# A change to a kernel

A Trainium2 kernel in Tile. Each change is traced through the code before it is run; then its result is given, and at the end why.

## The inputs

From the reference program:

~~~python
kernel_name = 'mk_decoder_postln_d4_seqx_r8_6f4fea'
~~~

The reference program's inputs, by name, type and shape:

~~~text
x: float32 [16, 128, 256]
ctx_2048: float32 [16, 128, 256]
mask_BxSxS2_ff0: float32 [16, 128, 128]
L0_attn_Wq: float32 [256, 2048]
L0_attn_Wk: float32 [256, 2048]
L0_attn_Wv: float32 [256, 2048]
L0_attn_Wa: float32 [256, 16]
L0_attn_ba: float32 [16]
L0_attn_Wb: float32 [256, 16]
L0_attn_bb: float32 [16]
L0_attn_Wg: float32 [256, 2048]
L0_attn_Wo: float32 [2048, 256]
L0_attn_qconv_w: float32 [2048, 1, 4]
L0_attn_qconv_b: float32 [2048]
L0_attn_kconv_w: float32 [2048, 1, 4]
L0_attn_kconv_b: float32 [2048]
L0_attn_vconv_w: float32 [2048, 1, 4]
L0_attn_vconv_b: float32 [2048]
L0_attn_ln_g: float32 [128]
L0_attn_ln_b: float32 [128]
L0_xattn_Wq: float32 [256, 256]
L0_xattn_bq: float32 [256]
L0_xattn_Wk: float32 [256, 256]
L0_xattn_bk: float32 [256]
L0_xattn_Wv: float32 [256, 256]
L0_xattn_bv: float32 [256]
L0_ffn_ln_gamma: float32 [256]
L0_ffn_ln_beta: float32 [256]
L0_ffn_spline_bases: float32 [64, 4, 16]
L0_ffn_spline_slopes: float32 [64, 4, 16]
L0_ffn_output_scale: float32 [64]
L1_attn_W_Q: float32 [16, 256, 16]
L1_attn_W_K: float32 [16, 256, 16]
L1_attn_W_V: float32 [16, 256, 16]
L1_attn_W_G: float32 [256, 256]
L1_attn_W_O: float32 [256, 256]
L1_attn_gn_weight: float32 [256]
L1_attn_gn_bias: float32 [256]
L1_xattn_wq: float32 [256, 256]
L1_xattn_bq: float32 [256]
L1_xattn_wkv: float32 [512, 256]
L1_xattn_bkv: float32 [512]
L1_xattn_wp: float32 [256, 256]
L1_xattn_bp: float32 [256]
L1_ffn_wq_gate: int32 [704, 256]
L1_ffn_s_gate: float32 [704]
L1_ffn_wq_up: int32 [704, 256]
L1_ffn_s_up: float32 [704]
L1_ffn_wq_down: int32 [256, 704]
L1_ffn_s_down: float32 [256]
L2_attn_w_q_down: float32 [192, 256]
L2_attn_q_norm_w: float32 [192]
L2_attn_w_q_up: float32 [3072, 192]
L2_attn_w_kv_down: float32 [128, 256]
L2_attn_kv_norm_w: float32 [64]
L2_attn_w_kv_up: float32 [4096, 64]
L2_attn_w_o: float32 [256, 2048]
L2_ffn_W_g: float32 [1024, 256]
L2_ffn_W_u: float32 [1024, 256]
L2_ffn_W_d: float32 [256, 1024]
L3_attn_W_in: float32 [8512, 256]
L3_attn_conv_w: float32 [4352, 1, 4]
L3_attn_conv_b: float32 [4352]
L3_attn_dt_bias: float32 [64]
L3_attn_A_log: float32 [64]
L3_attn_D_param: float32 [64]
L3_attn_norm_w: float32 [4096]
L3_attn_W_out: float32 [256, 4096]
L3_xattn_gamma: float32 []
L3_ffn_W1: float32 [1024, 256]
L3_ffn_B1: float32 [1024]
L3_ffn_W2: float32 [256, 1024]
L3_ffn_B2: float32 [256]
~~~

## The kernel

This version passes the check below. Parts that the changes do not touch are left out, as marked.

~~~python
import math
from contextlib import ExitStack
import numpy as np
import concourse.bacc as bacc
import concourse.bass as bass
import concourse.tile as tile
from concourse import bass_isa, mybir
from concourse.bass_utils import run_bass_kernel_spmd
F32 = mybir.dt.float32
BF16 = mybir.dt.bfloat16
I32 = mybir.dt.int32
AF = mybir.ActivationFunctionType
ALU = mybir.AluOpType
AX = mybir.AxisListType
PSUM = bass.MemoryType.PSUM
NB = 16
S = 128
D = 256
NG = 4
# ... lines 20 to 26 stand in the diff
    def add(self, name, a):
        self.at[name] = (self.n, self.n + a.shape[-1])
        self.n += a.shape[-1]
        self.parts.append(a)
    def array(self):
        return np.ascontiguousarray(np.concatenate(self.parts, axis=-1))
def _per_partition(a, width=128):
    a = np.asarray(a)
    n = a.shape[0]
    chunks = -(-n // width)
    if chunks * width != n:
        pad = np.zeros((chunks * width - n,) + a.shape[1:], a.dtype)
        a = np.concatenate([a, pad], axis=0)
# ... lines 40 to 42 left out
def _constants():
    f = np.float32
    p = np.arange(128)[:, None]
    t = np.arange(128)[None, :]
    c = {}
    c["ident"] = (p == t).astype(f)
    c["tri_le"] = (p <= t).astype(f)
    c["tri_gt"] = (p > t).astype(f)
    c["tri_s"] = (p <= t).astype(f) / f(128.0)
    p32, t32 = p % 32, np.arange(32)[None, :]
    lv = [((p32 >> l) % 2 == 0) & ((t32 >> l) == (p32 >> l) + 1) for l in range(5)]
    c["levels"] = np.concatenate([m.astype(f) for m in lv], axis=1)
    c["ident32"] = (p32 == t32).astype(f)
# ... lines 56 to 61 stand in the diff
    c["iota17"] = np.broadcast_to(np.arange(17, dtype=f), (128, 17))
    c["neghalf"] = np.full((128, 4), -0.5, f)
    gam = (1.0 - np.exp(np.linspace(np.log(1.0 / 32), np.log(1.0 / 64), 16))).astype(f)
    dm = (t - p)[None].astype(np.float64)
    dec = np.where(dm >= 0, gam.astype(np.float64)[:, None, None] ** np.maximum(dm, 0), 0.0)
    dec = dec.reshape(4, 4, 128, 128).transpose(2, 1, 0, 3)
    c["ret_decay"] = dec.reshape(128, 2048).astype(f)
    xscale = (np.arange(0, 16, 2, dtype=f) + f(6.4)) / f(22.4)
    pos = np.arange(128, dtype=f)
    scale = (xscale.astype(np.float64)[None, :] ** (pos[:, None].astype(np.float64) / 64)).astype(f)
    inv = (1.0 / 10000.0 ** (np.arange(8, dtype=np.float64) / 8)).astype(f)
    ang = (pos[:, None] * inv[None, :]).astype(f).astype(np.float64)
    sgn = np.tile(np.array([-1.0, 1.0]), 8)[None, :]
    def terms(sc):
        return (
            np.repeat(np.cos(ang) * sc, 2, axis=1).T,
            (np.repeat(np.sin(ang) * sc, 2, axis=1) * sgn).T,
        )
    cq, sq = terms(scale.astype(np.float64))
    ck, sk = terms(1.0 / scale.astype(np.float64))
    c["xpos_q"] = np.tile(np.concatenate([cq, sq], axis=0), (4, 1)).astype(f)
    c["xpos_kc"] = np.tile(ck, (8, 1)).astype(f)
    c["xpos_ks"] = np.tile(sk, (8, 1)).astype(f)
    inv = (1.0 / 500000.0 ** (np.arange(0, 64, 2, dtype=np.float64) / 64)).astype(f)
    ang = (pos[:, None] * inv[None, :]).astype(f).astype(np.float64)
    sgn = np.tile(np.array([-1.0, 1.0]), 32)[None, :]
    co = np.repeat(np.cos(ang), 2, axis=1)
    si = np.repeat(np.sin(ang), 2, axis=1) * sgn
    one = np.ones((64, 128))
    c["rope_ce"] = np.concatenate([one, co.T], axis=0).astype(f)
    c["rope_co"] = np.concatenate([co.T, one], axis=0).astype(f)
    c["rope_sT"] = np.tile(si.T, (2, 1)).astype(f)
    c["rope_c"] = co.astype(f)
    c["rope_s"] = si.astype(f)
    return c
def _swap(a, axis):
    n = a.shape[axis]
    return np.take(a, np.arange(n) ^ 1, axis=axis)
def _layout(i):
# ... lines 101 to 105 left out
    d["ctxT"] = i["ctx_2048"].reshape(NB * S, D).T
    d["mask"] = i["mask_BxSxS2_ff0"]
    ctx = i["ctx_2048"]
    tok = np.arange(S)
    par = (tok // 16) % 2
    eo = np.zeros((S, NB, 2, D), np.float32)
    for e in range(2):
        eo[par == e, :, e, :] = ctx.transpose(1, 0, 2)[par == e]
    d["ctx_eo"] = eo.reshape(S, -1)
    e1 = eo.copy()
# ... lines 116 to 118 left out
    vp = np.zeros((2, 128, NB, 8, 32), np.float32)
    cv = ctx.transpose(2, 0, 1).reshape(2, 128, NB, 8, 16)
    vp[:, :, :, 0::2, :16] = cv[:, :, :, 0::2]
    vp[:, :, :, 1::2, 16:] = cv[:, :, :, 1::2]
    d["ctx_vp"] = vp.transpose(1, 2, 0, 3, 4).reshape(128, -1)
    rows, cols, consts = Packer(), Packer(), Packer()
    def row(name, a):
        rows.add(name, np.asarray(a).reshape(-1))
    def col(name, a, width=128):
        cols.add(name, _per_partition(a, width))
    w = np.stack([i["L0_attn_W" + n].reshape(D, 16, 128) for n in "kqvg"], axis=2)
    d["s0_w"] = w.reshape(D, 16 * 512)
    d["s0_wab"] = cat([i["L0_attn_Wa"], i["L0_attn_Wb"]], axis=1)
    d["s0_wo"] = i["L0_attn_Wo"]
    row("s0_bab", cat([i["L0_attn_ba"], i["L0_attn_bb"]]))
    for n in "kqv":
        col("s0_cw" + n, i[f"L0_attn_{n}conv_w"][:, 0, :])
    for n in "kqv":
        col("s0_cb" + n, i[f"L0_attn_{n}conv_b"])
    col("s0_lng", i["L0_attn_ln_g"])
    col("s0_lnb", i["L0_attn_ln_b"])
    d["s1_w"] = cat([i["L0_xattn_W" + n].T for n in "qkv"], axis=1)
    col("s1_bq", i["L0_xattn_bq"])
    col("s1_bk", i["L0_xattn_bk"])
    row("s1_bv", i["L0_xattn_bv"])
    row("s2_g", i["L0_ffn_ln_gamma"])
    row("s2_b", i["L0_ffn_ln_beta"])
    d["s2_sl"] = i["L0_ffn_spline_slopes"].reshape(256, 16)
    d["s2_tbl"] = cat(
# ... lines 148 to 152 left out
        axis=1,
    )
    def heads(wt, second):
        both = cat([wt, second], axis=2)
        return both.transpose(1, 0, 2).reshape(D, 512)
    wq, wk = i["L1_attn_W_Q"], i["L1_attn_W_K"]
    d["s3_wqk"] = cat(
        [heads(wq, _swap(wq, 2)), heads(wk, wk), heads(_swap(wk, 2), _swap(wk, 2))], axis=1
    )
    d["s3_wvg"] = cat(
        [i["L1_attn_W_V"].transpose(1, 0, 2).reshape(D, D), i["L1_attn_W_G"]], axis=1
    )
    d["s3_wo"] = i["L1_attn_W_O"]
    row("s3_gw", i["L1_attn_gn_weight"])
    row("s3_gb", i["L1_attn_gn_bias"])
# ... lines 168 to 170 left out
    col("s4_bq", i["L1_xattn_bq"])
    col("s4_bk", i["L1_xattn_bkv"][:256])
    row("s4_bv", i["L1_xattn_bkv"][256:])
    row("s4_bp", i["L1_xattn_bp"])
    d["s5_wgu"] = np.stack([i["L1_ffn_wq_gate"].T, i["L1_ffn_wq_up"].T], axis=1)
    d["s5_wd"] = i["L1_ffn_wq_down"].T
    col("s5_sg", i["L1_ffn_s_gate"])
    col("s5_su", i["L1_ffn_s_up"])
    row("s5_sd", i["L1_ffn_s_down"])
    kvd = i["L2_attn_w_kv_down"].T
    d["s6_wd"] = cat([i["L2_attn_w_q_down"].T, kvd, _swap(kvd[:, 64:], 1)], axis=1)
# ... lines 182 to 188 left out
    col("s6_qn", i["L2_attn_q_norm_w"])
    kn, one = i["L2_attn_kv_norm_w"], np.ones(64, np.float32)
    col("s6_kn", np.stack([cat([kn, one]), cat([one, kn]), cat([kn, kn])], axis=1))
    d["s8_wgu"] = np.stack([i["L2_ffn_W_g"].T, i["L2_ffn_W_u"].T], axis=1)
    d["s8_wd"] = i["L2_ffn_W_d"].T
    win = i["L3_attn_W_in"].T
    zx = np.stack([win[:, :4096].reshape(D, 32, 128), win[:, 4096:8192].reshape(D, 32, 128)], axis=2)
# ... lines 196 to 198 left out
    col("s9_cw", i["L3_attn_conv_w"][:, 0, :])
    col("s9_cb", i["L3_attn_conv_b"])
    col("s9_d", np.repeat(i["L3_attn_D_param"], 64))
    col("s9_nw", i["L3_attn_norm_w"])
    row("s9_dtb", i["L3_attn_dt_bias"])
    row("s9_al", i["L3_attn_A_log"])
    row("s10_gamma", i["L3_xattn_gamma"])
    d["s11_w1"] = i["L3_ffn_W1"].T
    d["s11_w2"] = i["L3_ffn_W2"].T
    row("s11_b1", i["L3_ffn_B1"])
    row("s11_b2", i["L3_ffn_B2"])
# ... lines 210 to 214 left out
    d = {k: np.ascontiguousarray(v) for k, v in d.items()}
    return d, {"rows": rows.at, "cols": cols.at, "consts": consts.at}
def bc(ap, *shape):
    return ap.to_broadcast(list(shape))
def in_flight(units, n, gap=1):
    active, units, since, more = [], iter(units), gap, True
    while active or more:
        if more and since >= gap and len(active) < n:
            u = next(units, None)
            if u is None:
                more = False
            else:
                active.append(u)
# ... lines 228 to 233 stand in the diff
    def __getattr__(self, name):
        f = getattr(self.of, name)
        if name in ("tensor", "vector", "scalar", "gpsimd"):
            return Ordered(self.tc, f)
        if name == "sync":
            return f
        return lambda *a, **k: self.tc.keep_in_program_order(f(*a, **k))
class Decoder:
    def __init__(self, ctx, nc, tc, aps, out, at, stages):
        self.nc, self.tc, self.a, self.out, self.at = nc, tc, aps, out, at
        self.stages = stages
        self.base = ctx.enter_context(tc.tile_pool(name="base", bufs=1))
        self.small = ctx.enter_context(tc.tile_pool(name="small", bufs=4))
        self.setup()
    def ps(self, *shape, dtype=F32):
        return self._bank(self.psA, "A", shape, dtype)
    def pt(self, *shape, dtype=F32):
        return self._bank(self.psB, "B", shape, dtype)
# ... lines 252 to 263 left out
    def sm(self, *shape, tag, bufs=None):
        return self.small.tile([128, *shape], F32, tag=tag, name=tag, bufs=bufs)
    def row(self, name):
        lo, hi = self.at["rows"][name]
        return self.rows[:, lo:hi]
    def col(self, name):
        lo, hi = self.at["cols"][name]
        return self.cols[:, lo:hi]
    def const(self, pool, name, engine=None):
        lo, hi = self.at["consts"][name]
        t = pool.tile([128, hi - lo], F32, tag="c_" + name, name="c_" + name)
        (engine or self.nc.sync).dma_start(t, self.a["consts"][:, lo:hi])
        return t
    def setup(self):
        nc, base = self.nc, self.base
        self.ident = self.const(base, "ident")
        self.X = base.tile([128, NB, D], F32, name="X")
        xv = self.a["x"].rearrange("b s d -> s b d")
        for g in range(NG):
            nc.sync.dma_start(self.X[:, 4 * g : 4 * g + 4, :], xv[:, 4 * g : 4 * g + 4, :])
        self.xT = base.tile([128, 2, NB * S], F32, name="xT")
        n = self.a["rows"].shape[1]
        self.rows = base.tile([128, n], F32, name="rows")
        nc.gpsimd.dma_start(self.rows, self.a["rows"].to_broadcast([128, n]))
        n = self.a["cols"].shape[1]
        self.cols = base.tile([128, n], F32, name="cols")
# ... lines 290 to 295 stand in the diff
        nc.vector.memset(self.ones, 1.0)
    def rsqrt(self, out, var, eps, n, scale=None):
        nc = self.nc
        ve = self.sm(4, tag="rs_ve")[:, :n]
        if scale is None:
            nc.gpsimd.tensor_scalar(ve, var, eps, None, ALU.add)
        else:
            nc.gpsimd.tensor_scalar(ve, var, scale, eps, ALU.mult, ALU.add)
        nc.gpsimd.tensor_tensor(out, ve, self.neghalf[:, :n], ALU.pow)
    def moments(self, srcs, eps, tag):
        nc = self.nc
        n = len(srcs)
        mv = self.sm(4, 2, tag=tag + "_mv")
        sts = []
        for s in srcs:
            sts.append(self.sm(6, tag=tag + "_st", bufs=8))
# ... lines 312 to 314 left out
        rstd = self.sm(4, tag=tag + "_rs")
        self.rsqrt(rstd[:, :n], mv[:, :n, 1], eps, n)
        return mv, rstd
    def load_transposed(self, g):
        nc = self.nc
        for half in range(2):
            b0 = 4 * g + 2 * half
            p = self.pt(2, 2, 128)
            for b in range(2):
                for k in range(2):
                    nc.tensor.transpose(
                        p[:, b, k, :], self.X[:, b0 + b, 128 * k : 128 * k + 128], self.ident
                    )
            nc.scalar.copy(
# ... lines 329 to 342 stand in the diff
                self.X[:, 4 * g : 4 * g + 4, :],
            )
        else:
            self.load_transposed(g)
    def xTs(self, k, b, n=1):
        return self.xT[:, k, b * S : (b + n) * S]
    def mm(self, out, lhsT, rhs, k=0, n=1):
        self.nc.tensor.matmul(out, lhsT=lhsT, rhs=rhs, start=(k == 0), stop=(k == n - 1))
    def run(self):
        nc, tc = self.nc, self.tc
        sides = ("left", "right")
        names = list(self.stages)
# ... lines 355 to 360 left out
        for j, n in enumerate(names):
# ... lines 362 to 364 left out
            with (
                tc.tile_pool(name=f"k{n}", bufs=2, side=sides[n % 2]) as wk,
                tc.tile_pool(name=f"psA{n}", bufs=BANKS.get(n, (5, 3))[0], space=PSUM) as self.psA,
                tc.tile_pool(name=f"psB{n}", bufs=BANKS.get(n, (5, 3))[1], space=PSUM) as self.psB,
            ):
                if j == 0:
                    for g in range(NG):
# ... lines 372 to 374 left out
    def w0(self, pool):
        nc = self.nc
        w = {}
        w["tri_le"] = self.const(pool, "tri_le", nc.scalar)
        w["tri_gt"] = self.const(pool, "tri_gt", nc.scalar)
        w["tri_s"] = self.const(pool, "tri_s", nc.scalar)
        w["levels"] = self.const(pool, "levels", nc.scalar)
        w["ident32"] = self.const(pool, "ident32", nc.scalar)
# ... lines 383 to 385 left out
    def conv_silu(self, wk, dst, p, cw, cb, tag, bufs=None):
        nc = self.nc
        acc = wk.tile([128, 4, 128], F32, tag=tag + "_acc", name="acc", bufs=bufs)
        nc.scalar.activation(acc, p, AF.Identity, scale=cw[:, 3:4], bias=cb)
# ... lines 390 to 397 left out
    def s0(self, wk, w, last):
        nc = self.nc
        one = wk.tile([128, 3 * 64 + 3 * 16 + 2], F32, name="half_cols", bufs=1)
        lo = self.at["cols"]["s0_cwk"][0]
        hi = self.at["cols"]["s0_lnb"][1]
        nc.vector.tensor_scalar(one, self.cols[:, lo:hi], 0.5, None, ALU.mult)
# ... lines 404 to 408 left out
        be = wk.tile([128, NB, 16], F32, name="be", bufs=1)
        for g in range(NG):
# ... lines 411 to 414 left out
            nc.vector.tensor_tensor(
                z[:, 4 * g : 4 * g + 4, :], p, bc(self.row("s0_bab").unsqueeze(1), 128, 4, 32), ALU.add
# ... lines 417 to 421 left out
        nc.scalar.activation(tmp, tmp, AF.Exp)
        nc.scalar.activation(tmp, tmp, AF.Ln, bias=1.0)
        nc.vector.scalar_tensor_tensor(la, za, 0.0, tmp, ALU.min, ALU.subtract)
        full = []
        for n in range(2):
# ... lines 427 to 430 left out
            full.append((yf, xf))
        def heads():
            for hp in range(8):
# ... lines 434 to 445 left out
                for g in range(NG):
                    oT = wk.tile([128, 2, 4, 128], F32, tag="oT", name="oT", bufs=3)
                    for hh in range(2):
                        yield self.s0_unit(
                            wk, w, g, 2 * hp + hh, wh[:, :, hh * 512 : hh * 512 + 512],
                            cw, cb, lng, lnb, la, be, wo, oT, full[hh], last,
                        )
        self.nc = Ordered(self.tc, nc)
        in_flight(heads(), 4, 7)
        self.nc = nc
    def s0_unit(self, wk, w, g, h, wh, cw, cb, lng, lnb, la, be, wo, oT, full, last):
        nc = self.nc
        b0 = 4 * g
        quads = [slice(32 * r, 32 * r + 32) for r in range(4)]
        def t4(tag, bufs=2, m=128):
            return wk.tile([128, 4, m], F32, tag=tag, name=tag, bufs=bufs)
        def project(m):
            p = self.ps(4, 128)
            for k in range(2):
                self.mm(p, wh[:, k, 128 * m : 128 * m + 128], self.xTs(k, b0, 4), k, 2)
            return p
# ... lines 467 to 470 left out
        for m in range(6):
            if m < 4:
                p[m] = project(m)
# ... lines 474 to 476 left out
            if m < 3:
                acc[m] = t4("acc", 4)
                nc.scalar.activation(
                    acc[m], p[m], AF.Identity, scale=cw[:, m, h, 3:4], bias=cb[:, m, h : h + 1]
                )
            elif m == 3:
                gT = t4("gT", 4)
                nc.scalar.activation(gT, p[m], AF.Tanh, scale=0.5)
# ... lines 485 to 494 left out
            if m == 2:
                lam, bem = t4("lam"), t4("bem")
                for t, src, tri in ((lam, la, "tri_le"), (bem, be, "tri_s")):
                    nc.gpsimd.tensor_tensor(
                        t,
                        bc(src[:, b0 : b0 + 4, h : h + 1], 128, 4, 128),
                        bc(w[tri].unsqueeze(1), 128, 4, 128),
                        ALU.mult,
                    )
            if m == 3:
# ... lines 505 to 507 left out
                nc.scalar.activation(eb, pd, AF.Exp)
                nc.gpsimd.tensor_tensor(eb, eb, bem, ALU.mult)
            if m == 5:
                pv = self.pt(4, 128)
                for j in range(4):
                    nc.tensor.transpose(pv[:, j, :], vT[:, j, :], self.ident)
                v = t4("v", 4)
                nc.scalar.copy(v, pv)
# ... lines 516 to 552 left out
        for l in range(1, 5):
# ... lines 554 to 568 left out
            else:
                for r, q in enumerate(quads):
                    nc.scalar.copy(yf[q, :, q], py[q])
                for r, q in enumerate(quads[:3]):
                    lo = 32 * (r % 2)
# ... lines 574 to 594 left out
        lo, hi = slice(0, 64), slice(64, 128)
# ... lines 596 to 617 left out
        on = t4("on")
# ... lines 619 to 627 left out
        nc.scalar.activation(ot, p, AF.Identity, scale=lng, bias=lnb)
# ... lines 629 to 646 left out
    def s1(self, wk, w, last):
        nc = self.nc
        for g in range(NG):
# ... lines 650 to 681 left out
            nm = self.sm(4, tag="nm1")
            nc.vector.tensor_reduce(nm, sc, AX.X, ALU.max, negate=True)
            rs = self.sm(4, tag="rs1")
# ... lines 685 to 694 left out
            for half in range(2):
                p = self.pt(2, D)
                for j in range(2):
                    jj = 2 * half + j
# ... lines 699 to 713 left out
    def s2(self, wk, w, last):
# ... lines 715 to 730 left out
        for g in range(NG):
# ... lines 732 to 762 left out
            nc.vector.tensor_tensor(
                ts.rearrange("p b (c t) -> p (b c) t", t=8),
                ts.rearrange("p b (c t) -> p (b c) t", t=8),
                bc(cs.rearrange("p b c -> p (b c)").unsqueeze(2), 128, 32, 8),
                ALU.add,
            )
            best = self.sm(4, tag="best2")
            nc.vector.tensor_reduce(best, ts, AX.X, ALU.max)
            oh = oh_all[:, 4 * g : 4 * g + 4, :]
            nc.vector.tensor_tensor(oh, ts, bc(best.unsqueeze(2), 128, 4, 64), ALU.is_equal)
            nc.gpsimd.tensor_tensor(
                sg.rearrange("p b (t j) -> p (b t) j", j=4),
                xf.rearrange("p b (t j) -> p (b t) j", j=4),
                bc(oh.rearrange("p b t -> p (b t)").unsqueeze(2), 128, 256, 4),
# ... lines 777 to 779 left out
            nc.vector.tensor_reduce(
                xs, sg.rearrange("p b (t j) -> p b j t", j=4), AX.X, ALU.add
# ... lines 782 to 784 left out
            for e, (red, comb) in enumerate(((ALU.min, ALU.add), (ALU.max, ALU.subtract))):
                ext = self.sm(4, tag="ext2")
                nc.vector.tensor_reduce(ext, xs, AX.X, red)
                cand = wk.tile([128, 4, 64], F32, tag="cand2", name="cand2")
                nc.vector.tensor_tensor(cand, oh, bc(ext.unsqueeze(2), 128, 4, 64), ALU.mult)
                nc.vector.tensor_tensor(cand, cand, away, comb)
                m = wk.tile([128, 64], F32, tag="m2", name="m2")
                nc.vector.tensor_reduce(m, cand.rearrange("p b t -> p t b"), AX.X, red)
                nc.vector.tensor_tensor(run[:, e, :], run[:, e, :], m, red)
        p = self.pt(2, 128)
        for e in range(2):
            nc.tensor.transpose(p[:64, e, :], run[:, e, :], self.ident)
        tbl = w["tbl"]
        nc.vector.tensor_reduce(tbl[:, 129:130], p[:64, 0, :], AX.X, ALU.min)
        nc.vector.tensor_reduce(tbl[:, 130:131], p[:64, 1, :], AX.X, ALU.max)
        for g in range(NG):
            oh = oh_all[:, 4 * g : 4 * g + 4, :]
            xs = xs_all[:, 4 * g : 4 * g + 4, :]
            p = self.pt(4, 128)
            for j in range(4):
                nc.tensor.transpose(p[:64, j, :], oh[:, j, :], self.ident)
            ohT = wk.tile([64, 4, 128], F32, tag="ohT2", name="ohT2")
            nc.scalar.copy(ohT, p[:64])
            gt = wk.tile([128, 4, 131], F32, tag="gt2", name="gt2")
            for half in range(2):
                p = self.ps(2, 131)
                for j in range(2):
                    self.mm(p[:, j, :], ohT[:, 2 * half + j, :], tbl[:, :131])
                nc.scalar.copy(gt[:, 2 * half : 2 * half + 2, :], p)
            den = self.sm(4, tag="den2")
            nc.vector.tensor_tensor(den, gt[:, :, 130], gt[:, :, 129], ALU.subtract)
            nc.vector.tensor_scalar(den, den, 1e-8, None, ALU.add)
            nc.vector.reciprocal(den, den)
            u = self.sm(4, 4, tag="u2")
            nc.vector.tensor_tensor(u, xs, bc(gt[:, :, 129:130], 128, 4, 4), ALU.subtract)
            nc.vector.tensor_tensor(u, u, bc(den.unsqueeze(2), 128, 4, 4), ALU.mult)
            nc.vector.tensor_scalar(u, u, 0.0, float(np.float32(1.0 - 1e-6)), ALU.max, ALU.min)
            u16 = self.sm(16, tag="u16")
            nc.vector.tensor_scalar(u16, u.rearrange("p b j -> p (b j)"), 16.0, None, ALU.mult)
            ge = wk.tile([128, 16, 17], F32, tag="ge2", name="ge2")
            nc.vector.tensor_tensor(
                ge, bc(u16.unsqueeze(2), 128, 16, 17), bc(w["iota17"].unsqueeze(1), 128, 16, 17),
                ALU.is_ge,
            )
            gi = self.sm(16, tag="gi2")
            nc.vector.tensor_reduce(gi, ge[:, :, 1:16], AX.X, ALU.add)
# ... lines 831 to 833 left out
            for e in range(2):
# ... lines 835 to 839 left out
                s = self.sm(16, tag=f"sel2{e}")
                nc.vector.tensor_reduce(s, pr.rearrange("p b (j c) -> p (b j) c", c=16), AX.X, ALU.add)
                sel.append(s)
# ... lines 843 to 849 left out
            for j in range(4):
                nc.gpsimd.tensor_tensor(
                    fv[:, j], bc(oh[:, j, :].unsqueeze(2), 128, 64, 4),
                    bc(u[:, j, :].unsqueeze(1), 128, 64, 4), ALU.mult,
# ... lines 854 to 856 left out
            self.finish(g, last)
    def w3(self, pool):
        nc = self.nc
        w = {n: self.const(pool, n, nc.scalar) for n in ("xpos_q", "xpos_kc", "xpos_ks", "ret_decay")}
# ... lines 861 to 867 left out
    def s3(self, wk, w, last):
        nc = self.nc
        dec = w["ret_decay"].rearrange("p (i c t) -> p i c t", i=4, c=4)
        for g in range(NG):
            q = wk.tile([128, 4, 4, 128], F32, tag="q3", name="q3")
            kk = wk.tile([128, 4, 4, 128], F32, tag="k3", name="k3")
            for c in range(4):
                ps = []
                for m in range(3):
                    p = self.ps(4, 128)
                    for k in range(2):
                        lo = m * 512 + c * 128
                        self.mm(p, w["wqk"][:, k, lo : lo + 128], self.xTs(k, 4 * g, 4), k, 2)
                    ps.append(p)
                def tab(n):
                    return bc(w[n].unsqueeze(1), 128, 4, 128)
# ... lines 884 to 886 left out
                nc.vector.tensor_tensor(kk[:, c], ps[2], tab("xpos_ks"), ALU.mult)
                nc.gpsimd.tensor_tensor(kk[:, c], kk[:, c], t, ALU.add)
            for j in range(4):
# ... lines 890 to 894 left out
                nc.scalar.copy(v, p[:, :D])
                gate = wk.tile([128, D], F32, tag="gate3", name="gate3")
                nc.scalar.activation(gate, p[:, D:], AF.Silu)
                banks = [self.ps(4, 128) for _ in range(4)]
                for c in range(4):
                    for i in range(4):
                        r = slice(32 * i, 32 * i + 32)
                        self.mm(banks[i][:, c, :], kk[r, c, j, :], q[r, c, j, :])
                ret = wk.tile([128, 4, 4, 128], F32, tag="ret3", name="ret3")
                for i in range(4):
                    nc.vector.tensor_tensor(ret[:, i], banks[i], dec[:, i], ALU.mult)
                y = self.pt(16, 16)
# ... lines 907 to 910 left out
                mean = self.sm(16, tag="mean3")
                nc.vector.tensor_reduce(mean, y, AX.X, ALU.add)
                nc.vector.tensor_scalar(mean, mean, 1.0 / 16.0, None, ALU.mult)
                yc = wk.tile([128, 16, 16], F32, tag="yc3", name="yc3")
                nc.vector.tensor_tensor(yc, y, bc(mean.unsqueeze(2), 128, 16, 16), ALU.subtract)
                sq = wk.tile([128, 16, 16], F32, tag="sq3", name="sq3")
                nc.gpsimd.tensor_tensor(sq, yc, yc, ALU.mult)
                var = self.sm(16, tag="var3")
                nc.vector.tensor_reduce(var, sq, AX.X, ALU.add)
# ... lines 920 to 923 left out
                nc.gpsimd.tensor_tensor(yc, yc, bc(var.unsqueeze(2), 128, 16, 16), ALU.mult)
                yf = yc.rearrange("p h d -> p (h d)")
                nc.gpsimd.tensor_tensor(yf, yf, self.row("s3_gw"), ALU.mult)
                nc.gpsimd.tensor_tensor(yf, yf, self.row("s3_gb"), ALU.add)
                nc.gpsimd.tensor_tensor(yf, yf, gate, ALU.mult)
                self.project(wk, yf, w["wo"], b, "3")
            self.finish(g, last)
    def project(self, wk, y, wo, b, tag, bias=None):
        nc = self.nc
        p = self.pt(2, 128)
        for k in range(2):
            nc.tensor.transpose(p[:, k, :], y[:, 128 * k : 128 * k + 128], self.ident)
        yT = wk.tile([128, 2, 128], F32, tag="yT" + tag, name="yT")
        nc.scalar.copy(yT, p)
        p = self.pt(D)
        for k in range(2):
            self.mm(p, yT[:, k, :], wo[:, k, :], k, 2)
        nc.vector.tensor_tensor(self.X[:, b, :], p, self.X[:, b, :], ALU.add)
        if bias is not None:
            nc.gpsimd.tensor_tensor(self.X[:, b, :], self.X[:, b, :], bias, ALU.add)
    def qdq(self, wk, dst, src, n, tag):
        nc = self.nc
        s = self.sm(4, tag="qs" + tag)[:, :n]
        rs = self.sm(4, tag="qr" + tag)[:, :n]
        nc.vector.tensor_reduce(s, src, AX.X, ALU.max, apply_absolute_value=True)
        nc.vector.tensor_scalar(s, s, 1.0 / 127.0, 1e-8, ALU.mult, ALU.max)
        nc.vector.reciprocal(rs, s)
        for j in range(n):
# ... lines 952 to 958 stand in the diff
        nc = self.nc
        w = {}
        for n in ("wq", "wp"):
            w[n] = pool.tile([128, 2, D], F32, name=n + "4")
            nc.sync.dma_start(w[n], self.a["s4_" + n].rearrange("(c p) e -> p c e", p=128))
        w["wkv"] = pool.tile([128, 2, 512], F32, name="wkv4")
        nc.sync.dma_start(w["wkv"], self.a["s4_wkv"].rearrange("(k p) c -> p k c", p=128))
        return w
    def s4(self, wk, w, last):
        nc = self.nc
        wT = {}
        for n in ("wq", "wp"):
            self.qdq(wk, w[n], w[n], 2, "w4")
            p = self.pt(2, 2, 128)
            for k in range(2):
                for c in range(2):
# ... lines 975 to 1069 stand in the diff
            p = self.pt(2, 2, 128)
            for j in range(2):
                for k in range(2):
                    nc.tensor.transpose(
                        p[:, k, j, :], src[:, 2 * half + j, 128 * k : 128 * k + 128], self.ident
                    )
            nc.scalar.copy(dst[:, :, 2 * half : 2 * half + 2, :], p)
    HID5 = 704
    def w5(self, pool):
        nc = self.nc
        w = {"gu_i": pool.tile([128, 2, 2, 704], I32, name="gu5i")}
        nc.sync.dma_start(w["gu_i"], self.a["s5_wgu"].rearrange("(k p) m h -> p k m h", p=128))
        w["d_i"] = pool.tile([128, 6, D], I32, name="d5i")
# ... lines 1083 to 1087 left out
    def s5(self, wk, w, last):
# ... lines 1089 to 1094 left out
        for g in range(NG):
            hT = wk.tile([128, 6, 512], F32, tag="h5", name="h5")
            for c in range(6):
                n = 128 if c < 5 else 64
                ps = []
                for m in range(2):
# ... lines 1101 to 1105 left out
                    ps.append(p)
                t = wk.tile([128, 512], F32, tag="t5", name="t5")
                nc.scalar.activation(t[:n], ps[0][:n], AF.Silu, scale=self.col("s5_sg")[:n, c : c + 1])
                nc.vector.scalar_tensor_tensor(
                    hT[:n, c, :], ps[1][:n], self.col("s5_su")[:n, c : c + 1], t[:n], ALU.mult, ALU.mult
                )
            for half in range(2):
                p = self.pt(2, D)
                for j in range(2):
                    for c in range(6):
                        n = 128 if c < 5 else 64
                        lo = (2 * half + j) * 128
                        self.mm(p[:, j, :], hT[:n, c, lo : lo + 128], wd[:n, c, :], c, 6)
                t = wk.tile([128, 2, D], F32, tag="y5", name="y5")
                nc.vector.tensor_tensor(t, p, bc(self.row("s5_sd").unsqueeze(1), 128, 2, D), ALU.mult)
                xs = self.X[:, 4 * g + 2 * half : 4 * g + 2 * half + 2, :]
                nc.gpsimd.tensor_tensor(xs, xs, t, ALU.add)
            self.finish(g, last)
    def w6(self, pool):
        nc = self.nc
        names = ("rope_ce", "rope_co", "rope_sT", "rope_c", "rope_s", "neg_causal")
        w = {n: self.const(pool, n, nc.scalar) for n in names}
# ... lines 1128 to 1130 left out
        for k, r in enumerate((slice(0, 128), slice(128, 192))):
# ... lines 1132 to 1140 left out
    def s6(self, wk, w, last):
# ... lines 1142 to 1146 left out
        keys = [wk.tile([128, NB * S], F32, name=f"keys6_{e}", bufs=1) for e in range(2)]
        ckv = wk.tile([128, NB, 64], F32, name="ckv6", bufs=1)
        qn, kn = self.col("s6_qn"), self.col("s6_kn")
        def latents(b):
# ... lines 1151 to 1154 left out
            ms = self.sm(2, tag="ms6")
# ... lines 1156 to 1161 left out
            rs = self.sm(2, tag="rs6")
            nc.vector.tensor_scalar(ms[:, 1:2], ms[:, 1:2], 3.0, None, ALU.mult)
            self.rsqrt(rs, ms, 1e-6, 2, scale=1.0 / 192.0)
# ... lines 1165 to 1169 left out
            nc.vector.tensor_scalar(t[:, :192], p[:, :192], rs[:, 0:1], None, ALU.mult)
            nc.vector.tensor_scalar(t[:, 256:320], p[:, 192:256], rs[:, 1:2], None, ALU.mult)
            yield
            nc.gpsimd.tensor_copy(ckv[:, b, :], t[:, 256:320])
            pq = self.pt(4, 128)
            nc.tensor.transpose(pq[:, 0, :], t[:, :128], self.ident)
            nc.tensor.transpose(pq[:64, 1, :], t[:, 128:192], self.ident)
            nc.tensor.transpose(pq[:, 2, :], t[:, 256:384], self.ident)
            nc.tensor.transpose(pq[:, 3, :], t[:, 192:320], self.ident)
            ts = slice(b * S, b * S + S)
            nc.scalar.activation(cqT[:, ts], pq[:, 0, :], AF.Copy, scale=qn[:, 0:1])
            nc.scalar.activation(cqT2[:, ts], pq[:64, 1, :], AF.Copy, scale=qn[:64, 1:2])
            nc.vector.tensor_scalar(keys[0][:, ts], pq[:, 2, :], kn[:, 0:1], None, ALU.mult)
            nc.vector.tensor_scalar(keys[1][:, ts], pq[:, 3, :], kn[:, 1:2], None, ALU.mult)
        def absorb(hq):
# ... lines 1185 to 1188 left out
            wkv = wk.tile([128, 4, 2, 64], F32, tag="wkv6", name="wkv6")
            nc.sync.dma_start(
                wkv,
# ... lines 1192 to 1201 left out
            for h in range(4):
                self.mm(p[:, 0, h, :], wqn[:, h, :128], wkv[:, h, 0, :])
                self.mm(p[:64, 1, h, :], wqn[:, h, 128:], wkv[:, h, 0, :])
            for h in range(4):
                n, e = 2 * hq + h // 2, h % 2
                cs = slice(64, 128) if e else slice(0, 64)
                nc.vector.tensor_copy(w["q", 0][:, n, e, cs], p[:, 0, h, :])
                nc.scalar.copy(w["q", 1][:, n, e, cs], p[:64, 1, h, :])
            yield
            p = self.pt(2, D)
            for h in range(4):
                e = h % 2
                self.mm(p[64 * e : 64 * e + 64, h // 2, :], wkv[:, h, 1, :], wo[:, h, :])
# ... lines 1215 to 1221 left out
        scale = 1.0 / math.sqrt(192.0)
        cos = [bc(w[n].unsqueeze(1), 128, 4, 128) for n in ("rope_ce", "rope_co")]
        sin = bc(w["rope_sT"].unsqueeze(1), 128, 4, 128)
        def queries(g, hq, q):
            ts = slice(g * 512, g * 512 + 512)
            for n in range(2):
# ... lines 1228 to 1233 left out
                for e in range(2):
# ... lines 1235 to 1239 left out
                    r = slice(0, 64) if e else slice(64, 128)
                    nc.gpsimd.tensor_tensor(q[r, h], q[r, h], u[r], ALU.add)
                yield
        def attend(g, hq, j, q):
            b = 4 * g + j
            bs = slice(b * S, b * S + S)
            p = self.ps(4, 128)
            for h in range(4):
                self.mm(p[:, h, :], self.identb, neg, 0, 2)
                self.mm(p[:, h, :], q[:, h, j, :], keys[h % 2][:, bs], 1, 2)
            nm = self.sm(4, tag="nm6")
            nc.vector.tensor_reduce(nm, p, AX.X, ALU.max)
            nc.vector.tensor_scalar(nm, nm, -scale, None, ALU.mult)
            yield
            e = wk.tile([128, 4, 128], F32, tag="e6", name="e6", bufs=4)
            rs = self.sm(4, tag="rse6")
# ... lines 1256 to 1267 left out
            eT = wk.tile([128, 4, 128], F32, tag="eT6", name="eT6", bufs=3)
# ... lines 1269 to 1274 left out
            oT = wk.tile([128, 2, 128], F32, tag="oT6", name="oT6", bufs=3)
# ... lines 1276 to 1284 left out
        def units():
# ... lines 1286 to 1300 left out
    def width_attention(self, wk, one, gamma, last):
        nc = self.nc
        npad = [wk.tile([128, 512], F32, name=f"npad7_{n}", bufs=1) for n in range(3)]
# ... lines 1304 to 1308 left out
    def width_unit(self, wk, one, gamma, npad, b, last):
        nc = self.nc
        scale = 0.25
        eo = wk.tile([128, 2, D], F32, tag="eo7", name="eo7", bufs=3)
        e1 = wk.tile([128, 2, D], F32, tag="e17", name="e17", bufs=3)
        vp = wk.tile([128, 2, 8, 32], F32, tag="vp7", name="vp7", bufs=3)
# ... lines 1315 to 1318 left out
        xb = self.X[:, b, :]
        for mc in range(2):
            banks = [self.ps(2, D) for _ in range(4)]
# ... lines 1322 to 1324 left out
            for i in range(4):
                lo = 128 * mc + 32 * i + 16
# ... lines 1327 to 1330 left out
        pm = self.pt(2, 2, 128)
        for r in range(2):
            for mc in range(2):
                lo = 256 * r + 128 * mc
                self.mm(pm[:, r, mc, :], npad[:, lo : lo + 128], self.ident)
        xp = wk.tile([128, 2, D], F32, tag="xp7", name="xp7", bufs=3)
# ... lines 1337 to 1343 left out
        for n in range(2):
            banks = [self.ps(2, D) for _ in range(4)]
# ... lines 1346 to 1359 left out
        for k in range(4):
            for i in range(4):
                n, par = k // 2, k % 2
# ... lines 1363 to 1405 left out
        nc.vector.tensor_reduce(am, src, AX.X, ALU.max, apply_absolute_value=True)
# ... lines 1407 to 1414 left out
    def s8(self, wk, w, last):
# ... lines 1416 to 1420 left out
        for g in range(NG):
# ... lines 1422 to 1429 left out
            q, _, s = self.quantise(wk, xh, "8")
            rs = self.sm(4, tag="rs8")
# ... lines 1432 to 1471 left out
    def s9(self, wk, w, last):
        nc = self.nc
        one = dict(bufs=1)
        half = wk.tile([128, 34 * 5], F32, name="half9", **one)
        lo = self.at["cols"]["s9_cw"][0]
# ... lines 1477 to 1494 left out
        nc.scalar.activation(da, da, AF.Ln, bias=1.0)
# ... lines 1496 to 1514 left out
        with self.tc.tile_pool(name="psC9", bufs=1, space=PSUM) as psC:
            def units():
# ... lines 1517 to 1524 left out
    def s9_unit(self, wk, w, g, c, cw, cb, dt, da, gm, sq, out, last):
        nc = self.nc
        def t4(tag, bufs=2):
# ... lines 1528 to 1538 left out
        for p, lo in ((px, 128), (pz, 0)):
# ... lines 1540 to 1542 left out
        nc.scalar.activation(acc, px, AF.Identity, scale=cw[:, c, 3:4], bias=cb[:, c : c + 1])
        nc.scalar.activation(th, pz, AF.Tanh, scale=0.5)
# ... lines 1545 to 1602 left out
        oT = wk.tile([128, 2, 512], F32, tag="oT9", name="oT9")
# ... lines 1604 to 1610 left out
        rs = self.sm(4, tag="rs9")
        self.rsqrt(rs, ms, 4e-5, 4, scale=1.0 / 4096.0)
        yield
        for hf in range(2):
# ... lines 1615 to 1619 left out
            for j in range(2):
                xb = self.X[:, b0 + 2 * hf + j, :]
# ... lines 1622 to 1633 left out
    def s11(self, wk, w, last):
        nc = self.nc
        wq, sw = {}, {}
# ... lines 1637 to 1650 left out
        for g in range(NG):
            xq, am, _ = self.quantise(wk, self.X[:, 4 * g : 4 * g + 4, :], "11x")
# ... lines 1653 to 1660 left out
            for j in range(4):
# ... lines 1662 to 1672 left out
                hq, am2, _ = self.quantise(wk, h, "11h")
# ... lines 1674 to 1696 left out
    arrays, at = _layout(inputs)
# ... lines 1698 to 1701 left out
~~~

## The check

Each version is built for the chip and then run in the instruction-level simulator with its race detector on. The run must end, and the outputs must be finite and agree with the reference within bounds. A version can fail by a data race, a semaphore race, a deadlock, NaN or inf, wrong values, a read of memory that it has not written, or a refusal by the build. The simulator fills memory that was never written with NaN and refuses most reads of bytes that still belong to an earlier tile. Tile gives a tile its slot at its first write; tiles of one tag take their slots in the order in which the code first writes them, while other ready work may be reordered; a deadlock over slots is found when the kernel is built.

## Change 1, to the kernel above

~~~diff
--- before.py
+++ after.py
@@ -20,7 +20,7 @@
 MAGIC = 12582912.0
 BIG = 1.0e30
 NSTAGES = 12
-BANKS = {7: (6, 2), 9: (4, 2), 10: (6, 2)}
+BANKS = {4: (5, 3), 7: (6, 2), 9: (4, 2), 10: (6, 2)}
 class Packer:
     def __init__(self):
         self.at, self.parts, self.n = {}, [], 0
@@ -56,6 +56,8 @@
     c["neg_causal"] = np.where(t > p, f(-(2.0**100)), f(0.0)).astype(f)
     par = (np.arange(128) // 16) % 2
     c["parity"] = np.stack([par == 0, par == 1], axis=1).astype(f)
+    row0 = np.arange(128) % 32
+    c["spare"] = np.stack([row0 == 16, row0 == 0], axis=1).astype(f)
     c["one_of_32"] = np.broadcast_to((np.arange(32) == 0).astype(f), (128, 32))
     c["cidx"] = np.broadcast_to(np.arange(7, -1, -1, dtype=f), (128, 8))
     c["tidx"] = np.broadcast_to(np.arange(63, -1, -1, dtype=f), (128, 64))
@@ -228,6 +230,12 @@
                 since = 0
         active = [u for u in active if next(u, active) is not active]
         since += 1
+def rota(units, lags):
+    for n in range(len(units) + max(lags)):
+        for lag in lags:
+            if 0 <= n - lag < len(units):
+                next(units[n - lag], None)
+    assert all(next(u, units) is units for u in units)
 class Ordered:
     def __init__(self, tc, of):
         self.tc, self.of = tc, of
@@ -290,6 +298,7 @@
         nc.scalar.dma_start(self.cols, self.a["cols"])
         self.neghalf = self.const(base, "neghalf", nc.scalar)
         self.parity = self.const(base, "parity", nc.scalar)
+        self.spare = self.const(base, "spare", nc.scalar)
         self.identb = base.tile([128, 128], BF16, name="identb")
         nc.vector.tensor_copy(self.identb, self.ident)
         self.ones = base.tile([128, 1], F32, name="ones")
@@ -329,14 +338,19 @@
                 self.xT[:, :, b0 * S : (b0 + 2) * S].rearrange("p k (b t) -> p b k t", b=2), p
             )
     def finish(self, g, last=False):
+        for _ in self.finish_in_turns(g, last):
+            pass
+    def finish_in_turns(self, g, last=False):
         nc = self.nc
         bs = range(4 * g, 4 * g + 4)
         mv, rstd = self.moments([self.X[:, b, :] for b in bs], 1e-5, "ln")
+        yield
         for j, b in enumerate(bs):
             nc.vector.tensor_scalar(
                 self.X[:, b, :], self.X[:, b, :], mv[:, j, 0:1], rstd[:, j : j + 1],
                 ALU.subtract, ALU.mult,
             )
+        yield
         if last:
             nc.sync.dma_start(
                 self.out.rearrange("b s d -> s b d")[:, 4 * g : 4 * g + 4, :],
@@ -952,7 +966,7 @@
             nc.vector.tensor_scalar(
                 dst[:, j, :], src[:, j, :], rs[:, j : j + 1], MAGIC, ALU.mult, ALU.add
             )
-            nc.vector.tensor_scalar(
+            nc.gpsimd.tensor_scalar(
                 dst[:, j, :], dst[:, j, :], MAGIC, s[:, j : j + 1], ALU.subtract, ALU.mult
             )
     def w4(self, pool):
@@ -975,95 +989,167 @@
                     nc.tensor.transpose(p[:, k, c, :], w[n][:, c, 128 * k : 128 * k + 128], self.ident)
             wT[n] = wk.tile([128, 2, D], F32, name=n + "T4", bufs=1)
             nc.scalar.copy(wT[n].rearrange("p k (c f) -> p k c f", c=2), p)
+        w["wT"] = wT
         bkm = wk.tile([128, 2, 2], F32, name="bkm4", bufs=1)
         for par in range(2):
             nc.vector.tensor_scalar(
                 bkm[:, par, :], self.col("s4_bk"), self.parity[:, par : par + 1], None, ALU.mult
             )
-        vaug = [wk.tile([128, 4, 16, 17], F32, name=f"vaug4_{n}", bufs=1) for n in range(2)]
-        for t in vaug:
-            nc.vector.memset(t[:, :, :, 16:17], 1.0)
-        scale = 0.25
+        w["bkm"] = bkm
+        w["vp"] = [wk.tile([128, 4, 16, 32], F32, name=f"vp4_{n}", bufs=1) for n in range(2)]
+        for t in w["vp"]:
+            nc.gpsimd.memset(t, 1.0)
+        npad = [wk.tile([128, 2, 256], F32, name=f"npad4_{n}", bufs=1) for n in range(3)]
+        for t in npad:
+            nc.gpsimd.memset(t, 0.0)
+        kv = [[wk.tile([128, 2, 4, 2, 128], F32, tag=n, name=n) for n in ("k4", "k14")]]
+        self.nc = Ordered(self.tc, nc)
+        for _ in self.s4_keys(wk, w, 0, *kv[0], w["vp"][0]):
+            pass
+        units = []
         for g in range(NG):
-            ctxT = wk.tile([128, 2, 512], F32, tag="ctxT4", name="ctxT4")
-            nc.sync.dma_start(
-                ctxT,
-                self.a["ctxT"][:, g * 512 : g * 512 + 512].rearrange("(k p) t -> p k t", p=128),
-            )
-            xd = wk.tile([128, 4, D], F32, tag="xd4", name="xd4")
-            self.qdq(wk, xd, self.X[:, 4 * g : 4 * g + 4, :], 4, "x4")
-            xdT = wk.tile([128, 2, 4, 128], F32, tag="xdT4", name="xdT4")
-            self.transpose4(xdT, xd)
-            q = wk.tile([128, 2, 4, 128], F32, tag="q4", name="q4")
-            kk = wk.tile([128, 2, 4, 2, 128], F32, tag="k4", name="k4")
+            keys = None
+            if g + 1 < NG:
+                kv.append([wk.tile([128, 2, 4, 2, 128], F32, tag=n, name=n) for n in ("k4", "k14")])
+                keys = self.s4_keys(wk, w, g + 1, *kv[-1], w["vp"][(g + 1) % 2])
+            for j in range(4):
+                units.append(
+                    self.s4_unit(wk, w, g, j, *kv[g], w["vp"][g % 2], npad[j % 3], keys, last)
+                )
+        rota(units, [2, 4, 0, 3, 0, 1, 2, 1, 3, 4, 4, 5, 6, 7])
+        self.nc = nc
+    def s4_keys(self, wk, w, g, kk, k1, vp):
+        nc = self.nc
+        ctxT = wk.tile([128, 2, 512], F32, tag="ctxT4", name="ctxT4")
+        nc.sync.dma_start(
+            ctxT, self.a["ctxT"][:, g * 512 : g * 512 + 512].rearrange("(k p) t -> p k t", p=128)
+        )
+        for c in range(2):
+            p = self.pt(4, 128)
+            for k in range(2):
+                self.mm(p, w["wkv"][:, k, c * 128 : c * 128 + 128], ctxT[:, k, :], k, 2)
+            for par in range(2):
+                nc.scalar.activation(
+                    kk[:, c, :, par, :], p, AF.Identity,
+                    scale=self.parity[:, par : par + 1], bias=w["bkm"][:, par, c : c + 1],
+                )
+                nc.gpsimd.tensor_scalar(
+                    k1[:, c, :, par, :], kk[:, c, :, par, :], self.spare[:, par : par + 1], None, ALU.add
+                )
+            yield
+        for half in range(2):
+            p = self.pt(2, 16, 16)
+            for j in range(2):
+                for k in range(2):
+                    lo = (2 * half + j) * 128
+                    self.mm(
+                        p[:, j].rearrange("p h d -> p (h d)"), ctxT[:, k, lo : lo + 128],
+                        w["wkv"][:, k, 256:512], k, 2,
+                    )
+            for j in range(2):
+                nc.vector.tensor_tensor(
+                    vp[:, 2 * half + j, :, :16], p[:, j],
+                    self.row("s4_bv").rearrange("p (h d) -> p h d", h=16), ALU.add,
+                )
+            yield
+    def s4_unit(self, wk, w, g, j, kk, k1, vp, npad, keys, last):
+        nc = self.nc
+        b = 4 * g + j
+        xb = self.X[:, b, :]
+        wT, scale = w["wT"], 0.25
+        def t2(tag, bufs=3):
+            return wk.tile([128, 2, 128], F32, tag=tag, name=tag, bufs=bufs)
+        def flat(t):
+            return t.rearrange("p a b -> p (a b)")
+        if keys is not None:
+            next(keys, None)
+        yield
+        xd = wk.tile([128, 1, D], F32, tag="xd4", name="xd4", bufs=3)
+        self.qdq(wk, xd, self.X[:, b : b + 1, :], 1, "x4")
+        yield
+        p = self.pt(2, 128)
+        for k in range(2):
+            nc.tensor.transpose(p[:, k, :], xd[:, 0, 128 * k : 128 * k + 128], self.ident)
+        xdT = t2("xdT4")
+        nc.scalar.copy(xdT, p)
+        nc.gpsimd.tensor_tensor(xb, xb, self.row("s4_bp"), ALU.add)
+        yield
+        p = self.pt(2, 128)
+        for c in range(2):
+            for k in range(2):
+                self.mm(p[:, c, :], wT["wq"][:, k, c * 128 : c * 128 + 128], xdT[:, k], k, 2)
+        q = t2("q4", 4)
+        for c in range(2):
+            nc.scalar.activation(q[:, c], p[:, c], AF.Identity, bias=self.col("s4_bq")[:, c : c + 1])
+        yield
+        banks = [self.ps(2, 2, 128) for _ in range(4)]
+        for c in range(2):
+            for i in range(4):
+                r = slice(32 * i, 32 * i + 32)
+                self.mm(banks[i][:, c], q[r, c, :], kk[r, c, j])
+        for i in range(4):
+            lo = 32 * i + 16
+            nc.vector.tensor_reduce(
+                npad[:, :, lo : lo + 113 : 112], banks[i], AX.X, ALU.max, negate=True
+            )
+        yield
+        pm = self.pt(2, 2, 128)
+        for c in range(2):
+            for r in range(2):
+                nc.tensor.transpose(pm[:, r, c, :], npad[:, c, 128 * r : 128 * r + 128], self.ident)
+        xp = wk.tile([128, 2, 2, 128], F32, tag="xp4", name="xp4", bufs=3)
+        for r in range(2):
+            nc.vector.scalar_tensor_tensor(
+                xp[:, r], q, self.parity[:, r : r + 1], pm[:, r], ALU.mult, ALU.add
+            )
+        yield
+        e = wk.tile([128, 4, 2, 2, 128], F32, tag="e4", name="e4", bufs=3)
+        banks = [self.ps(2, 2, 128) for _ in range(4)]
+        for c in range(2):
+            for par in range(2):
+                for i in range(4):
+                    r = slice(32 * i, 32 * i + 32)
+                    self.mm(banks[i][:, c, par, :], k1[r, c, j, par, :], xp[r, par, c, :])
+        for i in range(4):
+            nc.scalar.activation(e[:, i], banks[i], AF.Exp, scale=scale)
+        yield
+        p = self.pt(2, 2, 128)
+        for c in range(2):
+            for par in range(2):
+                for i in range(4):
+                    h = 8 * c + 2 * i + par
+                    self.mm(p[32 * i : 32 * i + 32, par, c, :], vp[:, j, h, :], e[:, i, c, par, :])
+        oT = wk.tile([128, 2, 2, 128], F32, tag="oT4", name="oT4", bufs=3)
+        nc.scalar.copy(oT, p)
+        yield
+        p = self.pt(2, 8, 32)
+        for par in range(2):
             for c in range(2):
-                p = self.ps(4, 128)
-                for k in range(2):
-                    self.mm(p, wT["wq"][:, k, c * 128 : c * 128 + 128], xdT[:, k], k, 2)
-                nc.scalar.activation(q[:, c], p, AF.Identity, bias=self.col("s4_bq")[:, c : c + 1])
-                p = self.ps(4, 128)
-                for k in range(2):
-                    self.mm(p, w["wkv"][:, k, c * 128 : c * 128 + 128], ctxT[:, k, :], k, 2)
-                for par in range(2):
-                    nc.scalar.activation(
-                        kk[:, c, :, par, :], p, AF.Identity,
-                        scale=self.parity[:, par : par + 1], bias=bkm[:, par, c : c + 1],
-                    )
-            va = vaug[g % 2]
-            for half in range(2):
-                p = self.ps(2, 16, 16)
-                for j in range(2):
-                    for k in range(2):
-                        jj = 2 * half + j
-                        self.mm(
-                            p[:, j].rearrange("p h d -> p (h d)"), ctxT[:, k, jj * 128 : jj * 128 + 128],
-                            w["wkv"][:, k, 256:512], k, 2,
-                        )
-                for j in range(2):
-                    nc.vector.tensor_tensor(
-                        va[:, 2 * half + j, :, :16], p[:, j],
-                        self.row("s4_bv").rearrange("p (h d) -> p h d", h=16), ALU.add,
-                    )
-            o = wk.tile([128, 4, D], F32, tag="o4", name="o4")
-            for j in range(4):
-                banks = [self.ps(2, 2, 128) for _ in range(4)]
-                for c in range(2):
-                    for i in range(4):
-                        r = slice(32 * i, 32 * i + 32)
-                        self.mm(banks[i][:, c], q[r, c, j, :], kk[r, c, j])
-                nm = self.sm(16, tag="nm4")
-                e = wk.tile([128, 4, 4, 128], F32, tag="e4", name="e4")
-                eT = wk.tile([128, 4, 4, 128], F32, tag="eT4", name="eT4")
-                for i in range(4):
-                    bk = banks[i].rearrange("p c r t -> p (c r) t")
-                    ni = nm[:, 4 * i : 4 * i + 4]
-                    nc.vector.tensor_reduce(ni, bk, AX.X, ALU.max)
-                    nc.vector.tensor_scalar(ni, ni, -scale, None, ALU.mult)
-                    for n in range(4):
-                        nc.scalar.activation(
-                            e[:, i, n, :], bk[:, n, :], AF.Exp, scale=scale, bias=ni[:, n : n + 1]
-                        )
-                    p = self.pt(4, 128)
-                    for n in range(4):
-                        nc.tensor.transpose(p[:, n, :], e[:, i, n, :], self.ident)
-                    nc.vector.tensor_copy(eT[:, i], p)
-                p = self.pt(16, 17)
-                for c in range(2):
-                    for i in range(4):
-                        for par in range(2):
-                            h = 8 * c + 2 * i + par
-                            self.mm(p[:, h, :], eT[:, i, 2 * c + par, :], va[:, j, h, :])
-                rs = self.sm(16, tag="rs4")
-                nc.vector.reciprocal(rs, p[:, :, 16])
-                nc.vector.tensor_tensor(
-                    o[:, j, :].rearrange("p (h d) -> p h d", h=16), p[:, :, :16],
-                    bc(rs.unsqueeze(2), 128, 16, 16), ALU.mult,
-                )
-            od = wk.tile([128, 4, D], F32, tag="od4", name="od4")
-            self.qdq(wk, od, o, 4, "o4")
-            for j in range(4):
-                self.project(wk, od[:, j, :], wT["wp"], 4 * g + j, "4", bias=self.row("s4_bp"))
-            self.finish(g, last)
+                nc.tensor.transpose(
+                    p[:, par, 4 * c : 4 * c + 4, :].rearrange("p n d -> p (n d)"), oT[:, par, c, :], self.ident
+                )
+        rs = self.sm(2, 8, tag="rs4")
+        nc.vector.reciprocal(rs, p[:, :, :, 16])
+        od = wk.tile([128, 1, D], F32, tag="od4", name="od4", bufs=3)
+        nc.vector.tensor_tensor(
+            od.rearrange("p o (n r d) -> p (o r) n d", n=8, r=2), p[:, :, :, :16],
+            bc(rs.unsqueeze(3), 128, 2, 8, 16), ALU.mult,
+        )
+        self.qdq(wk, od, od, 1, "o4")
+        yield
+        p = self.pt(2, 128)
+        for k in range(2):
+            nc.tensor.transpose(p[:, k, :], od[:, 0, 128 * k : 128 * k + 128], self.ident)
+        odT = t2("odT4")
+        nc.scalar.copy(odT, p)
+        yield
+        p = self.pt(D)
+        for k in range(2):
+            self.mm(p, odT[:, k, :], wT["wp"][:, k, :], k, 2)
+        nc.vector.tensor_tensor(xb, p, xb, ALU.add)
+        if j == 3:
+            yield
+            yield from self.finish_in_turns(g, last)
     def transpose4(self, dst, src):
         nc = self.nc
         for half in range(2):
~~~

### Trace

1. The diff, hunk by hunk.
- `BANKS` gains `4: (5, 3)`, the default already used for stage 4: pool A has 5 banks, pool B has 3.
- `c["spare"]` is a new [128, 2] constant, and `self.spare` loads it in `setup`.
- `rota` is a new driver that steps generators by lags.
- `finish` becomes a drain of `finish_in_turns`, which has two yields.
- `qdq` moves its last `tensor_scalar` to gpsimd.
- `s4` is rewritten: `vp` (2 tiles) and `npad` (3 tiles) are fixed; `k4` and `k14` are tagged tiles; `s4_keys` and `s4_unit` are generators run under `Ordered`.

2. `spare`. It is added to `c` beside `parity` and fetched by the same `const`, which names its columns through `self.at["consts"]`. Column 0 marks rows 16 mod 32 and column 1 marks rows 0 mod 32. It is loaded before any use.

3. `qdq` on gpsimd. Its operands are `dst` (an SBUF tile or weight) and `s`, both in SBUF, and the number MAGIC. The Trainium skill's PSUM page bars GpSimd from PSUM only, and no PSUM operand appears here.

4. Counting `rota`. `s4_unit` has these stages: 0 keys, 1 qdq, 2 xdT, 3 q, 4 scores and max, 5 pm and xp, 6 exp, 7 value product, 8 od, 9 odT, 10 projection, and for j == 3 also 11 moments, 12 normalise, 13 load. That is 14 advances, equal to the length of `[2, 4, 0, 3, 0, 1, 2, 1, 3, 4, 4, 5, 6, 7]`.
Unit u receives stages 0 and 1 in round u, 2 and 3 in u+1, 4 and 5 in u+2, 6 and 7 in u+3, 8 to 10 in u+4, then 11, 12, 13 in u+5, u+6, u+7. There are 16 + 7 = 23 rounds; round 22 gives unit 15 its stage 13. The closing assertion holds.

5. Numerics of the max trick. `npad[:, :, lo : lo + 113 : 112]` with `lo = 32 * i + 16` writes columns 32i+16 and 32i+128, at most 224 of 256. After the transpose, r = 0 has -max on row 32i+16 and r = 1 on row 32i. Those are the rows where `spare` adds 1 to `k1`, and where `parity` leaves `kk` and `q` zero. The shift therefore enters once per head. `vp` is preset to 1.0 and only `:16` is overwritten, so column 16 gives the sum that `reciprocal` reads. This agrees with the softmax.

6. PSUM. Score matmuls with K = 32 start at rows 32i and write `banks[i]`, one bank per row tile, so two row tiles never share a bank within a stage. The value product writes quadrant 32i from K = 128 and never accumulates. Four banks of five are taken at once by stage 4, then by stage 6, each evacuated by its own stage. No fault arises here.

7. `vp` reuse. Does group 2 overwrite `vp[0]` before group 0 has read it? Half 0 of keys(2) runs in unit 6's stage 0 (round 6) and writes j = 0, 1. Unit 3's stage 7 is also in round 6, later, but reads j = 3. Half 1 writes j = 2, 3 in round 7. Units 2 and 3 have read by rounds 5 and 6, so the values survive.

8. `k4` and `k14`, the same question. They come from `wk.tile([128, 2, 4, 2, 128], F32, tag=n, name=n)` with no `bufs`, and the pool is `tc.tile_pool(name=f"k{n}", bufs=2, ...)`. Each tag therefore has two slots. kv[0] takes its slots before the rota, and kv[1] takes the others at round 0, when unit 0's stage 0 runs keys(1).
For g = 1 the loop appends kv[2] and gives keys(2) to units 4 to 7. Unit 4's stage 0 is in round 4, third in the round's order. There keys(2), c = 0, writes `kk[:, c, :, par, :]` with `nc.scalar.activation`, the first write of kv[2]. It needs the slot of kv[0].

9. When is kv[0] released? After its last reader. Unit 3 (group 0, j = 3) reads `kk[r, c, j]` in stage 4, at round 5, and `k1` in stage 6, at round 6. Both come after the round-4 write in program order. Units 2 and 3 also have `k1` reads pending then.

10. Could the write simply be postponed while those readers run? Under `self.nc = Ordered(self.tc, nc)`, instructions on tensor, vector, scalar and gpsimd go through `keep_in_program_order`. In round 4, after the blocked scalar activation, unit 3 gets `nc.scalar.copy(xdT, p)` (stage 2) and the `nc.scalar.activation(q[:, c], ...)` (stage 3). Unit 3's score matmul needs `q`.
The chain is closed: the write to kv[2] waits for the release of kv[0]; the release waits for unit 3's score matmul; that waits for unit 3's `q`; and `q` follows the blocked write on the scalar queue. No third slot breaks it. It does not depend on timing, and it is met again for kv[3].

11. Remaining places. `q4` has 4 buffers: unit u writes it in round u+1 and last reads it in round u+2. `npad[j % 3]` is a fixed tile, so its reuse is ordered by tracked accesses. `xp4`, `e4` and `oT4` have 3 buffers with lives of at most two rounds. Each fits.
An SBUF total cannot be formed from the printed lines.

12. Weighing. The arithmetic, banks and generator counts hold. The certain fault is the two-slot `k4`/`k14` rotation: a third group's first write stands one or two rounds ahead of the first group's last reads, on queues held in program order. A slot deadlock is found at build, before any value could be wrong. The forecast is that the build reports a deadlock.

Verdict before the run: it deadlocks (chance of passing: 4 in 100).

### Result

The version deadlocked.

~~~text
DeadlockException: Deadlock detected!
Tile k4_29299 (needed by I-29536, InstActivation from kernel.py::248) is waiting for a slot of tag 'k4' (without tag= or offset=, a tile's tag is its name) of pool 'k4' (bufs=2); all of that tag's slots are held by k4_29265, k4_29297.
If the tiles on a line above must be live at the same time, raise bufs= for their tag or give some of them another tag.
  line 1785, in kernel: build(nc, arrays, at, range(NSTAGES))
  line 1780, in build: with tile.TileContext(nc) as tc, ExitStack() as ctx:
~~~

## Trying a fix

Steps 8 to 10 found this. `k4_29265` and `k4_29297` are `kv[0]` and `kv[1]`; I-29536 is the `nc.scalar.activation` writing `kv[2]`, and line 248 lies outside the printed numbering's certainty. `k14` has the later last reader, so the refill is put after stage 6.

~~~diff
--- before.py
+++ after.py
@@ -1062,6 +1062,4 @@
         def flat(t):
             return t.rearrange("p a b -> p (a b)")
-        if keys is not None:
-            next(keys, None)
         yield
         xd = wk.tile([128, 1, D], F32, tag="xd4", name="xd4", bufs=3)
@@ -1094,4 +1092,6 @@
             )
         yield
+        if keys is not None:
+            next(keys, None)
         pm = self.pt(2, 2, 128)
         for c in range(2):
~~~

Key steps move to stage 5. Unit 4 starts `kv[2]` in round 6 at the seventh place; unit 3's stage 6 reads `k14` in that round at the fourth. Steps end in round 9, and unit 8 reads `kv[2]` first in round 10. `kv[1]` and `kv[3]` fit likewise. The first yield stays, so 14 advances remain and no slot is added. The uncounted SBUF total or a hidden value fault is the remaining risk. Chance of passing: 85 in 100.

The patched version passed the check.

The run confirms that moving the `keys` advance to stage 5 cures the fault; the patched version was not run on a chip. It gives up two rounds of lead for the key prefetch. `bufs=3` on both tags is another place only if SBUF holds 16 KiB more per partition. "outside the printed numbering's certainty" is false: with the diff's eight added lines, line 248 counts to `Ordered`'s `return lambda`.

## Why change 1 failed

The deciding rule comes from the code and the message: a tag's next first write needs a free slot, and kept program order must not put behind the write any work that the last reader of the tile in that slot depends on. In the kernel before the change, `k4` also had two slots; each group's tile was written and fully read before the next group's code.

On a chip. The build stops while the instructions are being ordered, so no program exists and nothing reaches a chip.

The trace in hindsight. The forecast was right. Steps 8 to 10 decided it, and their rounds recount correctly. Step 9's list of pending `k1` readers is incomplete: unit 1's stage 6 also follows in round 4, since lag 3 stands just after the first lag 0. Step 11 left the SBUF total open because lines are left out, and the deadlock did not settle the numerics of step 5. The patched version built and passed with that arithmetic and those buffer counts unchanged, which bears both out.

To carry over. When a software pipeline prefetches a group's tiles under kept program order, find the place in that order of each tile's first write and of the last read of the tile whose slot it takes; if the read comes later, start the write after it, where the tile is still ready for its first use, or give the tag another slot.
